# A change to a kernel

A Trainium2 kernel in Tile. Each change is traced through the code before it is run; then its result is given, and at the end why.

## The inputs

The reference program's inputs, by name, type and shape:

~~~text
x: float32 [4, 128, 96, 96]
L0_conv_in_proj_w: float32 [512, 32]
L0_conv_in_proj_b: float32 [512]
L0_conv_dw_w: float32 [256, 1, 5]
L0_conv_ssm_in_w: float32 [32, 256]
L0_conv_ssm_delta_w: float32 [32, 256]
L0_conv_ssm_delta_b: float32 [32]
L0_conv_ssm_b_w: float32 [32, 256]
L0_conv_ssm_b_b: float32 [32]
L0_conv_ssm_c_w: float32 [32, 256]
L0_conv_ssm_c_b: float32 [32]
L0_conv_ssm_d: float32 [32]
L0_conv_ssm_out_w: float32 [256, 32]
L0_conv_mix_w: float32 [256, 64]
L0_conv_mix_b: float32 [256]
L0_conv_out_proj_w: float32 [128, 256]
L0_conv_out_proj_b: float32 [128]
L0_conv_fuse_w: float32 [128, 512]
L0_conv_fuse_b: float32 [128]
~~~

## The kernel

This version passes the check below.

~~~python
from contextlib import ExitStack
import concourse.bass as bass
import concourse.tile as tile
from concourse import mybir
from concourse._compat import with_exitstack
from concourse.masks import make_identity
F32 = mybir.dt.float32
I32 = mybir.dt.int32
AF = mybir.ActivationFunctionType
ALU = mybir.AluOpType
P = 128
B, DIM, HH, WW = 4, 128, 96, 96
L = HH * WW
HID, MH, K = 256, 32, 5
GN_GROUPS, GN_EPS = 32, 1e-5
DMIN, DMAX = 0.999, 0.9999
MID, HALF = 0.99945, 0.00044998
PAD = K // 2
R = 4
LN = 16
NS = HH // LN
N = LN * WW // R
M = WW // R
LAG = 6
UB = 8
NP = NS * R
TURN = (1, 2, 3, 0)
@with_exitstack
def conv_preact_kernel(
    ctx: ExitStack,
    tc: tile.TileContext,
    xr: bass.AP,
    xs: bass.AP,
    small: bass.AP,
    fuse: bass.AP,
    main: bass.AP,
    out: bass.AP,
):
    nc = tc.nc
    wp = ctx.enter_context(tc.tile_pool(name="weights", bufs=1))
    big = ctx.enter_context(tc.tile_pool(name="big", bufs=1))
    sp = ctx.enter_context(tc.tile_pool(name="stats", bufs=2))
    ps = ctx.enter_context(tc.tile_pool(name="psum", bufs=1, space=bass.MemoryType.PSUM))
    dp = ctx.enter_context(tc.tile_pool(name="kept", bufs=1, space=bass.MemoryType.DRAM))
    acc = big.tile([P, HH, R, M], F32, name="acc")
    accf = acc.rearrange("p h r m -> p (h r m)")
    x_in = [big.tile([P, R, N + 1], F32, name=f"x_in{s}") for s in range(2)]
    phases = [
        (b, order, dirs)
        for b in range(B)
        for order, dirs in (("V", ((0, 2), (1, 3))), ("H", ((2, 0), (3, 1))))
    ]
    units = []
    for ph, (b, order, dirs) in enumerate(phases):
        for st in range(NS):
            for k, p in enumerate(TURN):
                for s in range(2):
                    units.append(
                        {
                            "b": b,
                            "order": order,
                            "lay": dirs[s][0],
                            "dir": dirs[s][1],
                            "st": st,
                            "step": ph * NS + st,
                            "p": p,
                            "s": s,
                            "end": k == R - 1,
                            "id": f"{ph}_{st}_{p}_{s}",
                        }
                    )
    NU = len(units)
    psum = ps.tile([P, 8, 512], F32, name="psum")
    SSM, TAPS, PROJ = 0, 0, (4, 5)
    FRONT = (7, 6, 2, 3)
    def bank(i):
        return psum[:, i, :]
    def mm(o, col, lhsT, rhs, start, stop):
        r = slice(32 * col, 32 * col + 32)
        nc.tensor.matmul(o[r, : rhs.shape[-1]], lhsT, rhs, start=start, stop=stop,
                         skip_group_check=True)
    gmeans = wp.tile([P, 2, P], F32, name="gmean")
    gmean = gmeans[:, 0, :]
    per = DIM // GN_GROUPS
    nc.gpsimd.memset(gmean, 1.0 / per)
    for base, step, mult in ((0, -per, 1), (per - 1, per, -1)):
        nc.gpsimd.affine_select(
            out=gmean,
            in_=gmean,
            compare_op=ALU.is_ge,
            fill=0.0,
            base=base,
            pattern=[[step, GN_GROUPS], [0, per]],
            channel_multiplier=mult,
        )
    for e in range(2):
        nc.gpsimd.tensor_copy(gmeans[:, 1, bass.ts(e, 64)], gmeans[:, 0, bass.ts(1 - e, 64)])
    gmask = wp.tile([P, 4], F32, name="gmask")
    nc.gpsimd.memset(gmask, 1.0)
    for base, step, mult in ((0, -MH, 1), (MH - 1, MH, -1)):
        nc.gpsimd.affine_select(
            out=gmask,
            in_=gmask,
            compare_op=ALU.is_ge,
            fill=0.0,
            base=base,
            pattern=[[step, 4]],
            channel_multiplier=mult,
        )
    SC = 384
    NSC = L // SC
    stats, free = {}, [FRONT[1]]
    def stats_of(b):
        if b not in stats:
            stats[b] = sp.tile([P, NSC, 6], F32, tag="bn", name=f"bn_{b}")
        return stats[b]
    def product(o, lhsT, rhs):
        for c in range(4):
            mm(o, c, lhsT[:, 32 * c : 32 * c + 32], rhs, True, True)
    def stats_first(b):
        mv = sp.tile([P, 2], F32, tag="mv", name=f"mv_{b}")
        nc.vector.bn_aggr(mv, stats[b].rearrange("p c s -> p (c s)"))
        yield
        pm = bank(free[0])
        product(pm[:, 0:1], gmean, mv[:, 0:1])
        mean = sp.tile([P, 1], F32, tag="mean", name=f"mean_{b}")
        nc.vector.tensor_copy(mean, pm[:, 0:1])
        dev = sp.tile([P, 1], F32, tag="dev", name=f"dev_{b}")
        nc.vector.tensor_sub(dev, mv[:, 0:1], mean)
        ex = sp.tile([P, 1], F32, tag="ex", name=f"ex_{b}")
        nc.vector.scalar_tensor_tensor(ex, dev, dev, mv[:, 1:2], ALU.mult, ALU.add)
        gm4 = sp.tile([P, 4], F32, tag="gm4", name=f"gm4_{b}")
        nc.vector.tensor_scalar_mul(gm4, gmask, mean)
        yield
        pv = bank(free[0])
        for e in range(2):
            product(pv[:, e : e + 1], gmeans[:, e, :], ex)
        var = sp.tile([P, 2], F32, tag="var", name=f"var_{b}")
        nc.vector.tensor_scalar_add(var, pv[:, 0:2], GN_EPS)
        inv = sp.tile([P, 2], F32, tag="inv", name=f"inv_{b}")
        std = sp.tile([P, 2], F32, tag="err", name="std")
        nc.scalar.activation(std, var, AF.Sqrt)
        nc.scalar.activation(first_table, std[:, 0:1], AF.Silu)
        nc.vector.reciprocal(inv, std)
        yield
        wns = sp.tile([P, 2, P], F32, tag="wn", name=f"wn_{b}")
        for e in range(2):
            nc.vector.tensor_scalar_mul(wns[:, e, :], w_in[:, e, :], inv[:, e : e + 1])
        wn = wns[:, 0, :]
        bn = sp.tile([P, 8], F32, tag="bnorm", name=f"bnorm_{b}")
        stats[b] = (wns, bn)
        yield
        pb = bank(free[0])
        product(pb[:, 0:4], wn, gm4)
        for g in range(4):
            for q in range(R):
                mm(pb[:, 4 + g : 5 + g], q, wn[0:32, 32 * g : 32 * g + 32], mean[0:32, :], True, True)
        nc.vector.tensor_sub(bn, b_in, pb[:, 0:8])
        nc.vector.tensor_scalar_mul(bn[:, 2:4], bn[:, 2:4], 0.5)
    def stats_finish(b):
        mv, mean, dev, ex, gm4, var, inv, err, wns, bn = (
            sp.tile([P] + shape, F32, tag=tag, name=f"{tag}_{b}")
            for tag, shape in (
                ("mv", [2]), ("mean", [1]), ("dev", [1]), ("ex", [1]), ("gm4", [4]), ("var", [2]),
                ("inv", [2]), ("err", [2]), ("wn", [2, P]), ("bnorm", [8]),
            )
        )
        wn, pm = wns[:, 0, :], bank(7)
        def newton():
            nc.gpsimd.tensor_mul(err, inv, inv)
            nc.gpsimd.tensor_mul(err, err, var)
            nc.gpsimd.tensor_scalar(err, err, -0.5, 1.5, ALU.mult, ALU.add)
            nc.gpsimd.tensor_mul(inv, inv, err)
        def gather():
            nc.vector.bn_aggr(mv, stats[b].rearrange("p c s -> p (c s)"))
        def means():
            product(pm[:, 0:1], gmean, mv[:, 0:1])
        def spreads():
            nc.vector.tensor_copy(mean, pm[:, 0:1])
            nc.gpsimd.tensor_sub(dev, mv[:, 0:1], mean)
            nc.gpsimd.tensor_mul(ex, dev, dev)
            nc.gpsimd.tensor_add(ex, ex, mv[:, 1:2])
            nc.gpsimd.tensor_scalar(gm4, gmask, mean, None, ALU.mult)
        def variances():
            for e in range(2):
                product(pm[:, e : e + 1], gmeans[:, e, :], ex)
        def guess():
            bits = inv.bitcast(I32)
            nc.vector.tensor_single_scalar(bits, var.bitcast(I32), 1, ALU.logical_shift_right)
            nc.vector.tensor_scalar(bits, bits, -1.0, float(0x5F3759DF), ALU.mult, ALU.add)
            newton()
        def scale_w():
            for e in range(2):
                nc.gpsimd.tensor_scalar(wns[:, e, :], w_in[:, e, :], inv[:, e : e + 1], None, ALU.mult)
        def biases():
            product(pm[:, 0:4], wn, gm4)
            for g in range(4):
                for q in range(R):
                    mm(pm[:, 4 + g : 5 + g], q, wn[0:32, 32 * g : 32 * g + 32], mean[0:32, :], True, True)
        def finish():
            nc.vector.tensor_sub(bn, b_in, pm[:, 0:8])
            nc.gpsimd.tensor_scalar(bn[:, 2:4], bn[:, 2:4], 0.5, None, ALU.mult)
            stats[b] = (wns, bn)
        return {
            (0, 0): gather,
            (1, 1): means,
            (1, 2): spreads,
            (2, 1): variances,
            (2, 2): lambda: nc.vector.tensor_scalar_add(var, pm[:, 0:2], GN_EPS),
            (3, 0): guess,
            (4, 0): newton,
            (5, 0): newton,
            (6, 0): scale_w,
            (7, 1): biases,
            (7, 2): finish,
        }
    def half(s):
        return slice(64 * s, 64 * s + 64)
    def fresh(step):
        return step * UB < NU and step % NS < NS // 2
    def load_front(step, s, r, q):
        if fresh(step):
            un = units[step * UB + s]
            nc.sync.dma_start(
                x_in[s][r, q, :], xs[un["b"], un["lay"], r, q, bass.ds(un["st"] * N, N + 1)]
            )
    def gate_at(un):
        return (un["p"] + PAD) % R, (un["p"] + PAD) // R
    def mirror(n):
        if n % NP < NP // 2:
            return None
        st, k = divmod(n % NP, R)
        return (NS - 1 - st) * R + TURN.index(R - 1 - TURN[k])
    def load_gate(i):
        if i < NU and mirror(i // 2) is None:
            un = units[i]
            q, _ = gate_at(un)
            nc.sync.dma_start(
                x_in[un["s"]][half(1 - un["s"]), q, :],
                xs[un["b"], un["lay"], half(1 - un["s"]), q, bass.ds(un["st"] * N, N + 1)],
            )
    def load(src, name, queue=nc.sync):
        t = wp.tile(list(src.shape), F32, tag=name, name=name)
        queue.dma_start(t, src)
        return t
    def load_x(chunks):
        for c, n in chunks:
            nc.sync.dma_start(accf[:, bass.ds(c * SC, n * SC)], xr[b0, :, bass.ds(c * SC, n * SC)])
            for e in range(c, c + n):
                nc.vector.bn_stats(stats_of(b0)[:, e, :], accf[:, bass.ts(e, SC)])
    rp = ctx.enter_context(tc.tile_pool(name="shared", bufs=1))
    def shared():
        return rp.tile([P, 16 * P], F32, tag="shared", name="shared")
    b0 = phases[0][0]
    mid = wp.tile([P, 1], F32, name="mid")
    nc.gpsimd.memset(mid, MID)
    first_table = wp.tile([P, 1], F32, name="first_table")
    nc.gpsimd.memset(first_table, 1.0)
    nc.scalar.activation(first_table, first_table, AF.Sqrt)
    w_small = load(small, "small", nc.scalar)
    load_x([(0, 1), (1, 1), (2, 1), (3, 2), (5, 2), (7, 3), (10, 4), (14, 4), (18, 4), (22, 2)])
    w_out_fuse = shared()
    nc.sync.dma_start(w_out_fuse[:, 0 : 2 * HID + 4 * P], fuse)
    w_main = load(main, "main")
    for s in range(2):
        load_front(0, s, half(s), slice(0, R))
    for i in range(UB):
        load_gate(i)
    w_dw = w_small[:, 0:64].rearrange("p (s g m) -> p s g m", s=2, g=4)
    b_in, w_tap, b_proj = w_small[:, 64:72], w_small[:, 72:77], w_small[:, 77:79]
    d_sb, b_mix, b_out, b_fuse = (w_small[:, a:b] for a, b in ((79, 80), (80, 82), (82, 83), (83, 84)))
    w_edge = w_small[:, 84:86]
    w_out = w_out_fuse[:, 0:HID]
    w_fuse = w_out_fuse[:, HID : HID + 4 * P].rearrange("p (d c) -> p d c", d=4)
    w_mix = w_out_fuse[:, HID + 4 * P : 2 * HID + 4 * P].rearrange("p (j c) -> p j c", j=2)
    w_of = w_out_fuse[:, 2 * HID + 4 * P :].rearrange("p (d j c) -> p d j c", d=4, j=2)
    w_in, w_proj = (
        w_main[:, bass.ts(e, HID)].rearrange("p (j c) -> p j c", j=2) for e in range(2)
    )
    w_so = w_main[:, bass.ts(2, HID)]
    def less_of(p):
        return 1 if p < 2 else 0
    def less_rows(s, p):
        low = 64 * ((less_of(p) + s + 1) % 2)
        return slice(low, low + 64)
    band = wp.tile([P, 2, R, 4, 32], F32, name="band")
    less = wp.tile([P, R, 4, 32], F32, name="less")
    w_fin = wp.tile([P, 4, 2, P], F32, name="w_fin")
    b_fin = wp.tile([P, 1], F32, name="b_fin")
    id32 = wp.tile([P, 32], F32, name="id32")
    ident = w_out_fuse[:, 2 * HID + 4 * P : 2 * HID + 5 * P]
    make_identity(nc, ident)
    for q in range(R):
        r = slice(32 * q, 32 * q + 32)
        nc.gpsimd.tensor_copy(id32[r, :], ident[r, r])
    for s in range(2):
        for p in range(R):
            for k in range(2):
                r, to = slice(0, P), band[:, s, p]
                if k == less_of(p):
                    r, to = less_rows(s, p), less[:, p]
                m = R * k - p + R - 1
                shape = [r.stop - r.start, 4, 32]
                nc.gpsimd.tensor_mul(
                    to[r],
                    id32[r].unsqueeze(1).broadcast_to(shape),
                    w_dw[r, s, :, m : m + 1].broadcast_to(shape),
                )
    nc.gpsimd.tensor_scalar_mul(b_proj[64:P, 0:1], b_proj[64:P, 0:1], 0.5)
    nc.gpsimd.tensor_scalar_mul(
        w_proj[:, :, 2 * MH : 3 * MH], w_proj[:, :, 2 * MH : 3 * MH], 0.5
    )
    wk = ctx.enter_context(tc.tile_pool(name="work", bufs=2))
    gates = [wk.tile([P, 2, 2, N], F32, tag=f"gate{e}", bufs=1, name=f"gate{e}") for e in range(2)]
    kept = [
        [dp.tile([P, 2, 2, N], F32, tag=f"kept{e}_{m}", name=f"kept{e}_{m}") for m in range(NP // 2)]
        for e in range(2)
    ]
    chunks = {}
    def chunks_of(t):
        un = units[min(2 * t, NU - 2)]
        st, k = divmod(t % NP, R)
        if t < LAG:
            return [(b0 + 1, t - 2)] if t > 1 else []
        if un["order"] == "V" and un["b"] + 1 < B and k > 1:
            return [(un["b"] + 1, 4 * st + 2 * (k - 2) + e) for e in range(2)]
        return []
    def load_chunks(t):
        ahead = chunks_of(t - 1) + chunks_of(t) + chunks_of(t + 1)
        for b, c in ahead if t > LAG + 1 else chunks_of(t):
            if (b, c) not in loaded and len(chunks) < 3:
                loaded.add((b, c))
                chunks[b, c] = wk.tile([P, SC], F32, tag="xs", bufs=3, name=f"xs_{b}_{c}")
                nc.sync.dma_start(chunks[b, c], xr[b, :, bass.ts(c, SC)])
    loaded = set()
    def stats_chunks(t):
        for b, c in chunks_of(t):
            nc.vector.bn_stats(stats_of(b)[:, c, :], chunks.pop((b, c)))
    sils = {}
    kept_sil = [
        [dp.tile([P, 2, 2, N + 1], F32, tag=f"sil{e}_{g}", name=f"sil{e}_{g}") for g in range(R)]
        for e in range(2)
    ]
    def front(i, banks):
        for _ in front_parts(i, banks):
            pass
    def front_parts(i, banks, half=False):
        step, g = divmod(i, R)
        if step * UB >= NU:
            return
        st = step % NS
        if st in (NS // 2, NS // 2 + 1):
            sils[step] = sils[step - 1 - 2 * (st - NS // 2)]
        elif st == NS - 1 and g < 3:
            load_silu(step, (g + 1,))
        elif g == 0 and fresh(step):
            sils[step] = wk.tile([P, 2, 2, 4, N + 1], F32, tag="sil", name=f"sil_{step}")
        if fresh(step):
            yield from compute_front(step, g, banks, half)
        if st == 0:
            for j in range(2):
                edges(step, g, j, nc.gpsimd)
        after_front(step, g)
    def edges(step, g, j, engine):
        sil = sils[step]
        if j == 0:
            for s in range(2):
                engine.memset(sil[64 * s : 64 * s + 64, s, 0, g, 0:1], 0.0)
        elif g < 2:
            engine.memset(sil[:, :, 1, g, 0:1], 0.0)
    def after_front(step, g):
        if step % NS == NS - 2:
            for s in range(2):
                load_front(step + 2, s, half(s), slice(g, g + 1))
        elif step % NS < NS - 2:
            for s in range(2):
                load_front(step + 1, s, slice(64 * s + 32, 64 * s + 64), slice(g, g + 1))
                if g == R - 1:
                    load_front(step + 1, s, slice(64 * s, 64 * s + 32), slice(0, R))
        if g == R - 1 and fresh(step):
            keep_lone(step)
        if step and step % NS == 0:
            keep_silu(step, g)
    def keep_silu(step, g):
        nc.sync.dma_start(kept_sil[step // NS % 2][g], sils[step][:, :, :, g, :])
    def load_silu(step, gs):
        if 0 in gs:
            sils[step] = wk.tile([P, 2, 2, 4, N + 1], F32, tag="sil", name=f"sil_{step}")
        for g in gs:
            nc.sync.dma_start(sils[step][:, :, :, g, :], kept_sil[step // NS % 2][g])
    def in_proj(step, g, s, j, bk):
        for c in range(4):
            in_proj_tile(step, g, s, j, bk, c)
    def in_proj_tile(step, g, s, j, bk, c):
        wn = stats[units[step * UB]["b"]][0]
        r = slice(64 * s + 32 * j, 64 * s + 32 * j + 32)
        m, q = (c, g) if j else (g, R - 1 - c if s else c)
        mm(bank(bk), c, wn[r, s, 32 * m : 32 * m + 32], x_in[s][r, q, :], True, True)
    def silu(step, g, s, j, bk):
        bn = stats[units[step * UB]["b"]][1]
        nc.scalar.activation(
            sils[step][:, s, j, g, :],
            bank(bk)[:, : N + 1],
            AF.Silu,
            bias=bn[:, 1:2] if j else bn[:, 4 + g : 5 + g],
        )
    def silu_both(step, g, j, b0):
        bn = stats[units[step * UB]["b"]][1]
        nc.scalar.activation(
            sils[step][:, :, j, g, :],
            psum[:, b0 : b0 + 2, : N + 1],
            AF.Silu,
            bias=bn[:, 1:2] if j else bn[:, 4 + g : 5 + g],
        )
    def compute_front(step, g, banks, half=False):
        parts = [(s, j) for s in range(2) for j in range(2)]
        for s, j in parts:
            in_proj(step, g, s, j, banks[2 * s + j])
        yield
        for s, j in parts:
            silu(step, g, s, j, banks[2 * s + j])
            if half and (s, j) == (0, 1):
                yield
    def gate(bi, s, j, to):
        un = units[bi]
        q, off = gate_at(un)
        r = slice(64 * (1 - s) + 32 * j, 64 * (1 - s) + 32 * j + 32)
        nc.tensor.matmul(bank(to)[:, :N], stats[un["b"]][0][r, s, :], x_in[s][r, q, off : off + N],
                         start=True, stop=True)
    def gate_tile(n, s, j, to, c):
        un = units[2 * n + s]
        q, off = gate_at(un)
        r = slice(64 * (1 - s) + 32 * j, 64 * (1 - s) + 32 * j + 32)
        mm(bank(to), c, stats[un["b"]][0][r, s, bass.ts(c, 32)], x_in[s][r, q, off : off + N],
           True, True)
    turning = (6, 0, 2)
    def ssm(bi, s):
        k = bi - NU + 8 + s
        return turning[k % 3] if bi >= NU - 8 else SSM + 2 * s
    def out_of(bi, s, j):
        z = tbs[bi]
        r = slice(64 * j + 32 * s, 64 * j + 32 * s + 32)
        nc.tensor.matmul(bank(ssm(bi, s) + j)[:, :N], w_so[r, bass.ts(j, P)], z[r, :],
                         start=(bi, s) not in seeded, stop=True, skip_group_check=True)
    def out_tile(bi, s, j, c):
        r = slice(64 * j + 32 * s, 64 * j + 32 * s + 32)
        mm(bank(ssm(bi, s) + j), c, w_so[r, bass.ds(j * P + 32 * c, 32)], tbs[bi][r, :], False, True)
    seeded = set()
    def under(bi, s):
        if bi + s == 0:
            return
        seeded.add((bi, s))
        nc.scalar.copy(psum[:, ssm(bi, s) : ssm(bi, s) + 2, :N], us[bi][:, s])
    def tanh_one(n, to, s, j, bk):
        bn = stats[units[2 * n]["b"]][1]
        nc.scalar.activation(
            to[:, s, j, :], bank(bk)[:, :N], AF.Tanh, bias=bn[:, 2 + j : 3 + j], scale=0.5
        )
    def tanh_into(n, to, j, source):
        bn = stats[units[2 * n]["b"]][1]
        nc.scalar.activation(to, source, AF.Tanh, bias=bn[:, 2 + j : 3 + j], scale=0.5)
    def keep(n):
        return kept[n // NP % 2][n % NP]
    old_gates = {}
    def tile_of(n):
        return gates[n % 2]
    def load_kept(n):
        m = mirror(n)
        if n % NP < 3 and 1 < n < NU // 2:
            nc.sync.dma_start(tile_of(n), kept[n // NP % 2][n % NP])
        if n < NU // 2 - R and m is not None:
            nc.sync.dma_start(tile_of(n), kept[n // NP % 2][m])
    def load_last(t):
        n = NU // 2 - R
        if t == n:
            lasts.append(wk.tile([P, 2, 2, 4, N + 1], F32, tag="sil", name="last_gates"))
        for e in ((0, 1), (), (2,), (3,))[t - n]:
            old_gates[n + e] = lasts[0][:, :, :, e, :N]
            nc.sync.dma_start(old_gates[n + e], kept[n // NP % 2][mirror(n + e)])
    lasts = []
    def gating(bi, s):
        v = units[bi + s]["v"] = us[bi][:, s]
        m = mirror(bi // 2)
        if m is None:
            g = tile_of(bi // 2)[:, s]
        else:
            g = old_gates.get(bi // 2, tile_of(bi // 2))[:, 1 - s, :, ::-1]
        pz = psum[:, ssm(bi, s) : ssm(bi, s) + 2, :N]
        if (bi, s) not in seeded:
            nc.vector.tensor_add(pz, pz, v)
        nc.vector.scalar_tensor_tensor(v, g, 1.0, pz, ALU.add, ALU.mult)
    us = {}
    def columns(step, sil, k):
        if fresh(step):
            return sil[..., k : k + N]
        return sil[..., 1 - k : 1 - k + N][..., ::-1]
    def blocks(step):
        return [sils[step][:, s if fresh(step) else 1 - s, 0] for s in range(2)]
    def conv(i, banks, alone=False):
        step, p = units[i]["step"], units[i]["p"]
        sil, k, b0 = blocks(step), less_of(p), min(banks)
        for s in range(2):
            for g in range(4):
                mm(bank(b0 + s), g, band[:, s, p, g, :], columns(step, sil[s][:, g, :], 1 - k),
                   True, alone)
    def alone(p):
        return p in (0, R - 1)
    edge_sil = [
        [dp.tile([4, 4, 32, N + 1], F32, tag=f"edge{e}_{st}", name=f"edge{e}_{st}") for st in range(NS // 2)]
        for e in range(2)
    ]
    lone = {}
    def edge_of(step):
        st = step % NS
        return edge_sil[step // NS % 2][st if fresh(step) else NS - 1 - st]
    def keep_lone(step):
        for e, r in enumerate((slice(96, P), slice(0, 32))):
            for s in range(2):
                nc.sync.dma_start(
                    edge_of(step)[2 * e + s].rearrange("g c n -> c g n"), sils[step][r, s, 0, :, :]
                )
    def load_lone(step):
        lone[step] = wk.tile([P, 4, N + 1], F32, tag="lone", bufs=1, name=f"lone_{step}")
        nc.sync.dma_start(lone[step], edge_of(step).rearrange("a g c n -> (g c) a n"))
    def add_lone(i, banks):
        step, p = units[i]["step"], units[i]["p"]
        k = less_of(p)
        if fresh(step):
            slots = lone[step][:, 0::3] if p else lone[step][:, 2:0:-1]
        else:
            slots = lone[step][:, 1:3] if p else lone[step][:, 3::-3]
        nc.vector.scalar_tensor_tensor(
            us[i][:, :, 0, :],
            columns(step, slots, k),
            w_edge[:, 1 - k : 2 - k],
            psum[:, banks[0] : banks[0] + 2, :N],
            ALU.mult,
            ALU.add,
        )
    def conv_less(i, banks, copy=True):
        step, p = units[i]["step"], units[i]["p"]
        sil, k, b0 = blocks(step), less_of(p), min(banks)
        for g in range(4):
            for s in range(2):
                r = less_rows(s, p)
                mm(bank(b0 + s), g, less[r, p, g, :], columns(step, sil[s][r, g, :], k),
                   False, True)
        if copy:
            copy_u(i, banks)
    def copy_u(i, banks):
        b0 = min(banks)
        if banks == PROJ:
            for s in range(2):
                nc.scalar.copy(us[i][:, s, 0, :], bank(b0 + s)[:, :N])
        else:
            nc.scalar.copy(us[i][:, :, 0, :], psum[:, b0 : b0 + 2, :N])
    def less_both(i, banks):
        step, p = units[i]["step"], units[i]["p"]
        sil, k = blocks(step), less_of(p)
        for g in range(4):
            for s in range(2):
                r = less_rows(s, p)
                mm(bank(banks[s]), g, less[r, p, g, :], columns(step, sil[s][r, g, :], k), False, True)
    def new_u(i):
        us[i] = wk.tile([P, 2, 2, N], F32, tag="u", bufs=LAG + 2, name=f"u_{units[i]['id']}")
    def taps(i, ks, first=None):
        un = units[i]
        step = un["step"]
        sil = sils[step][:, :, 1] if fresh(step) else sils[step][:, ::-1, 1, ::-1]
        part = psum[:, TAPS : TAPS + 2, :N]
        for k in ks:
            off, q = divmod(un["p"] + k, R)
            src = columns(step, sil[:, :, q, :], off)
            if k == 0 and first:
                first.tensor_scalar_mul(part, src, w_tap[:, 0:1])
            elif k == 0:
                nc.scalar.activation(part, src, AF.Copy, scale=w_tap[:, 0:1])
            else:
                nc.vector.scalar_tensor_tensor(
                    us[i][:, :, 1, :] if k == K - 1 else part,
                    src,
                    w_tap[:, k : k + 1],
                    part,
                    ALU.mult,
                    ALU.add,
                )
    scans, tbs, tms = {}, {}, {}
    qb, qc, qa, qs = (slice(MH * i, MH * (i + 1)) for i in range(4))
    def proj(i, banks, apart=False, between=None):
        step, p = units[i]["step"], units[i]["p"]
        if step not in scans:
            t0 = wk.tile([P, N, R], F32, tag="t0", name=f"t0_{step}")
            scans[step] = t0.rearrange("p n r -> p r n")
        ta = scans[step]
        tb = tbs[i] = wk.tile([P, N], F32, tag="t1", bufs=LAG + 1, name=f"t1_{units[i]['id']}")
        turns = [(e, j) for j in ((1, 0) if i else (0, 1)) for e in range(2)]
        apart = apart or not i
        for e, j in sorted(turns) if apart and i else turns:
            if i == 0 and (e, j) == (0, 0):
                first = front_parts(R, (5, 4, 2, 3), half=True)
                next(first)
                next(first)
                first_tap(2)
                for _ in first:
                    pass
            for c, cols in enumerate(((qb, qb, qa, qa), (qs, qs, qc, qc))[e]):
                first, end = (j == 0, j == 1) if apart else (j == 1, j == 0)
                mm(bank(banks[e]), c, w_proj[:, j, cols], us[i][:, c % 2, j, :], first, end)
        pa, pb = (bank(bk)[:, :N] for bk in banks)
        tm = tms[i] = wk.tile([P, N], F32, tag="tm", bufs=1, name=f"tm_{units[i]['id']}")
        nc.scalar.activation(tm, pa, AF.Tanh, bias=b_proj[:, 0:1])
        if between:
            between()
        nc.scalar.copy(tb[0:64, :], pb[0:64, :])
        by_scalar = i == NU - 2 or i > 2 * NP and i // 2 % NP == 7
        if by_scalar:
            nc.scalar.activation(
                ta[64:P, p, :], tm[64:P, :], AF.Identity, bias=mid[64:P, :], scale=HALF
            )
        nc.scalar.activation(tb[64:P, :], pb[64:P, :], AF.Tanh, bias=b_proj[64:P, 1:2])
        if not by_scalar:
            nc.gpsimd.tensor_scalar(*decay(i))
        nc.gpsimd.tensor_mul(ta[0:64, p, :], tb[0:64, :], tm[0:64, :])
    def decay(i):
        a = scans[units[i]["step"]][64:P, units[i]["p"], :]
        return (a, tms[i][64:P, :], HALF, MID, ALU.mult, ALU.add)
    def scale_s(i):
        s = tbs[i][0:64, :]
        nc.scalar.activation(s, s, AF.Copy, scale=d_sb[0:64, 0:1])
    def first_tap(i):
        if i < NU:
            taps(i, range(1))
    def scan(step, part):
        ta = scans[step]
        seq = ta.rearrange("p r n -> p (n r)")
        r = bass.ts(part, R * N // 2)
        if part:
            init = ta[64:P, R - 1, N // 2 - 1 : N // 2]
        elif units[step * UB]["st"] == 0:
            init = 0.0
        else:
            init = scans[step - 1][64:P, R - 1, N - 1 : N]
        nc.vector.tensor_tensor_scan(
            seq[64:P, r], seq[64:P, r], seq[0:64, r], init, ALU.mult, ALU.add
        )
    def outputs(i, copy=nc.gpsimd.tensor_copy, engine=nc.gpsimd, r=slice(0, N)):
        ta, tb, p = scans[units[i]["step"]], tbs[i], units[i]["p"]
        engine.tensor_mul(ta[0:64, p, r], tb[64:P, r], ta[64:P, p, r])
        engine.tensor_add(tb[0:64, r], ta[0:64, p, r], tb[0:64, r])
        if copy:
            copy(tb[64:P, :], tb[0:64, :])
    done, reload = [], []
    def send():
        for b, r in done:
            nc.sync.dma_start(out[b, :, r], accf[:, r])
            if b + 1 < B:
                reload.append((b + 1, r))
        done.clear()
    def accumulate(bu, bk, adder=nc.gpsimd, last=False):
        b, s, p, st = bu["b"], bu["s"], bu["p"], bu["st"]
        py = bank(bk)
        direct = last and (s == 1 or bu["order"] == "H")
        for j in range(2):
            for c in range(4):
                mm(py, c, w_fin[:, bu["dir"], j, 32 * c : 32 * c + 32], bu["v"][:, j, :],
                   j == 0, j == 1)
        y = py[:, :N]
        if not direct:
            ys = wk.tile([P, N], F32, tag="ys", bufs=4, name=f"ys_{bu['id']}")
            if s == 1 and bu["order"] == "H":
                nc.scalar.activation(ys, y, AF.Identity, bias=b_fin)
            else:
                nc.scalar.copy(ys, y)
            y = ys
        if s == 1:
            y, p, st = y[:, ::-1], R - 1 - p, NS - 1 - st
        if bu["order"] == "V":
            part = acc.rearrange("p (m q) r c -> p m q r c", q=R)[
                :, :, p, :, bass.ds(st * LN // R, LN // R)
            ]
            y = y.rearrange("p (c r m) -> p m r c", r=R, m=M)
        else:
            part = acc[:, bass.ts(st, LN), p, :]
            y = y.rearrange("p (h m) -> p h m", m=M)
        def add():
            if direct and s == 1 and bu["order"] == "H":
                adder.scalar_tensor_tensor(part, y, b_fin, part, ALU.add, ALU.add)
            else:
                adder.tensor_add(part, y, part)
            if bu["order"] == "H" and bu["st"] >= NS // 2 and bu["end"]:
                done.extend((b, bass.ts(2 * st + e, LN * WW // 2)) for e in range(2))
        return add
    later = {}
    def piece(t, place):
        later.pop((t % NP, place), lambda: None)()
    waiting, held = [], []
    def recurrence(t):
        i, k = 2 * t, t % R
        if k < 2 and 0 <= t // R - 1 < NU // UB:
            scan(t // R - 1, k)
        if 0 <= i - 10 < NU:
            outputs(i - 10)
    def head_banks(t):
        return PROJ if t % 2 or t >= LAG else FRONT[1::-1]
    early = [None]
    def pair(t):
        i = 2 * t
        banks = head_banks(t)
        if t == R:
            load_lone(1)
        if t:
            new_u(i)
            taps(i, range(1, K))
            conv(i, banks)
            conv_less(i, banks, False)
            for s in range(2):
                nc.vector.tensor_copy(us[i][:, s, 0, :], bank(min(banks) + s)[:, :N])
            first_tap(i + 2)
            front(t + R, FRONT if banks == PROJ else (5, 4, 2, 3))
        recurrence(t)
        stats_chunks(t)
        if t == 2:
            keep_lone(0)
        load_chunks(t + 2)
        proj(i, banks)
        n, s = divmod(t, 2)
        if s == 0:
            early[0] = tile_of(n) if n < 2 else shared()[:, : 4 * N].rearrange(
                "p (s j n) -> p s j n", s=2, j=2
            )
        for j in range(2):
            gate(2 * n, s, j, 2 + j)
        for j in range(2):
            tanh_one(n, early[0], s, j, 2 + j)
        load_gate(2 * n + s + UB)
        if s:
            nc.sync.dma_start(kept[0][n], early[0])
        if t > 0:
            s = tbs[i - 2][0:64, :]
            nc.gpsimd.tensor_scalar(s, s, d_sb[0:64, 0:1], None, ALU.mult)
    def pair_on(t):
        i, k, n, end = 2 * t, t % R, t - LAG, NU // 2
        bi, last = 2 * n, t == end - 1
        late = n > 1 and (n - 1) % (NP * 2) == 0
        un = units[i]
        single = alone(un["p"])
        step, g = divmod(t + R, R)
        fronted, gated = fresh(step), None
        if mirror(n + 1) is None and (n + 1) % NP > 2:
            gated = n + 1
            to = tile_of(gated)
        elif t % NP in (17, 18, 19) and t + LAG + 1 < end:
            gated = t + LAG + 1
            shift = t % NP - 17
            if shift == 0:
                early[0] = shared()[:, : 5 * N].rearrange("p (e n) -> p e n", n=N)
            to = early[0]
        banks, w = (PROJ, FRONT[:2]) if fronted else ((6, 7), PROJ)
        adder = (nc.vector, True) if last else ()
        front(t + R, FRONT)
        if k == 0 and un["st"] == NS // 2:
            lone[un["step"]] = lone[un["step"] - 1]
        elif k == 0:
            load_lone(un["step"])
        if not fronted:
            under(bi, 1)
        if t < end - 2:
            send()
        if len(reload) == 4 and (k == 1 or late):
            for b, r in reload:
                nc.sync.dma_start(accf[:, r], xr[b, :, r])
            reload.clear()
        new_u(i)
        taps(i, range(1, K))
        conv(i, banks, single)
        if single:
            add_lone(i, banks)
        recurrence(t)
        piece(t, 0)
        if single:
            stats_chunks(t)
        if t + 2 < end:
            load_chunks(t + 2)
        if fronted:
            under(bi, 1)
            under(bi, 0)
        for add in held:
            add()
        held.clear()
        def add_next(bk):
            if n:
                add = accumulate(waiting.pop(0), bk, *adder)
                held.append(add) if late or k == R - 1 and not last else add()
        add_next(w[0])
        if not fronted:
            if not single:
                conv_less(i, banks, False)
            under(bi, 0)
            if not single:
                copy_u(i, banks)
        add_next(w[1])
        if fronted:
            if not single:
                conv_less(i, banks)
            if t % NP == 20:
                scale_s(i - 4)
            scale_s(i - 2)
        def gate_of(s, j, bk):
            if gated is not None:
                gate(2 * gated, s, j, bk)
        gate_of(1, 1, 4)
        out_of(bi, 0, 0)
        out_of(bi, 0, 1)
        out_of(bi, 1, 1)
        gate_of(1, 0, 7)
        gate_of(0, 0, 6)
        out_of(bi, 1, 0)
        gate_of(0, 1, 5)
        piece(t, 1)
        for s in range(2):
            gating(bi, s)
            if s == 0 and gated is not None:
                for x, y in ((1, 4), (0, 5)):
                    if gated % NP > 2:
                        tanh_one(gated, to, x, 1, y)
                    else:
                        spot = to[:, (1 - x - shift) % 5]
                        tanh_into(gated, spot, 1, bank(y)[:, :N])
                        nc.sync.dma_start(keep(gated)[:, x, 1], spot)
        piece(t, 2)
        first_tap(i + 2)
        if gated is not None:
            if gated % NP > 2:
                both = to[:, :, 0]
            else:
                spot = 2 - shift
                both = to[:, spot : spot + 2]
            tanh_into(gated, both, 0, psum[:, 6:8, :N])
        if un["order"] == "V" and un["b"] + 1 < B and un["st"] == NS - 1 and k == R - 1:
            later.update(stats_finish(un["b"] + 1))
        if gated is not None:
            for s in range(2):
                load_gate(2 * gated + s + UB)
        if t % NP in (14, 15, 16, 17):
            for s in range(2):
                load_gate(2 * (t + 10) + s)
        if gated is not None:
            if gated % NP > 2:
                nc.sync.dma_start(keep(gated), to)
            else:
                nc.sync.dma_start(keep(gated)[:, :, 0], both)
        load_kept(n + 2)
        if last:
            for s in range(2):
                under(bi + 2, s)
            outputs(i - 8, None)
        proj(i, PROJ, not fronted)
        if not late:
            for add in held:
                add()
            held.clear()
        if not fronted and (t % NP != 19 or t + R >= end):
            scale_s(i - 2)
        waiting.extend(units[bi : bi + 2])
        if t >= end - 4:
            load_last(t)
        if not fronted and step % NS == NS - 2 and g == R - 1:
            load_silu(step + 1, (0,))
        if n % (NP * 2) == 0:
            send()
    def tail():
        first, end = NU // 2 - LAG, NU // 2
        wait = []
        def ssm_out(n):
            for s in range(2):
                for j in range(2):
                    out_of(2 * n, s, j)
        def z_copy(n):
            nc.scalar.copy(tbs[2 * n][64:P, :], tbs[2 * n][0:64, :])
        def gate_units(n):
            for s in range(2):
                gating(2 * n, s)
                under(2 * n + 2, s)
        def product(n, s, bk):
            if s == 0:
                accumulate(units[2 * n], bk)()
            else:
                wait.append(accumulate(units[2 * n + 1], bk, nc.vector, True))
        def add():
            wait.pop(0)()
            send()
        z_copy(first + 1)
        ssm_out(first)
        gate_units(first)
        adds = [accumulate(waiting.pop(0), bk) for bk in (4, 5)]
        scale_s(NU - 2)
        for part in range(2):
            scan(NU // UB - 1, part)
            outputs(2 * first + 4, None, r=bass.ts(part, N // 2))
        ssm_out(first + 1)
        outputs(2 * first + 8, None)
        for held_add in adds:
            held_add()
        gate_units(first + 1)
        outputs(2 * first + 6, None, nc.vector)
        outputs(2 * first + 10, None)
        product(first, 0, 4)
        product(first, 1, 5)
        z_copy(first + 2)
        product(first + 1, 0, 4)
        add()
        ssm_out(first + 2)
        for n in range(first + 2, end - 1):
            gate_units(n)
            z_copy(n + 1)
            product(n - 1, 1, 5)
            add()
            product(n, 0, 4)
            ssm_out(n + 1)
        last = 2 * (end - 1)
        half = N // 2
        for s in range(2):
            bu = units[last + s]
            v = us[last][:, s]
            g = old_gates[last // 2][:, 1 - s, :, ::-1]
            for e in range(2):
                r = bass.ts(e, half)
                pz = psum[:, ssm(last, s) : ssm(last, s) + 2, r]
                nc.vector.scalar_tensor_tensor(v[:, :, r], g[:, :, r], 1.0, pz, ALU.add, ALU.mult)
        spots = iter((5, 4, 2, 3, 7, 6))
        for i, s, e in ((-2, 1, 0), (-1, 0, 0), (-1, 0, 1), (-2, 1, 1), (-1, 1, 0), (-1, 1, 1)):
            i += NU // 2
            bu = units[2 * i + s]
            r = bass.ts(e, half)
            py = bank(next(spots))
            for j in range(2):
                for c in range(4):
                    mm(py, c, w_fin[:, bu["dir"], j, 32 * c : 32 * c + 32], us[2 * i][:, s, j, r],
                       j == 0, j == 1)
            y = py[:, :half]
            lines = bu["st"] * LN + e * LN // 2
            if s:
                lines = HH - lines - LN // 2
                y = y[:, ::-1]
            part = acc[:, bass.ds(lines, LN // 2), R - 1 - bu["p"] if s else bu["p"], :]
            y = y.rearrange("p (h m) -> p h m", m=M)
            if s == 0:
                nc.vector.tensor_add(part, y, part)
            else:
                nc.vector.scalar_tensor_tensor(part, y, b_fin, part, ALU.add, ALU.add)
            if bu["end"]:
                region = bass.ds(lines * WW, LN // 2 * WW)
                nc.sync.dma_start(out[bu["b"], :, region], accf[:, region])
    def start():
        def filler(n):
            nc.tensor.matmul(
                bank(7)[:, :n], accf[:, bass.ds(10 * SC, P)], accf[:, bass.ds(10 * SC, n)],
                start=True, stop=True,
            )
        def outer(d, i, copy):
            for j in range(2):
                nc.tensor.matmul(
                    bank(i)[:, bass.ts(j, P)], w_out[:, bass.ts(j, P)], w_fuse[:, d, :],
                    start=True, stop=True,
                )
            copy(w_of[:, d].rearrange("p j c -> p (j c)"), bank(i)[:, : 2 * P])
        def inner(ds, i):
            for n, (d, j) in enumerate((d, j) for d in ds for j in range(2)):
                nc.tensor.matmul(
                    bank(i)[:, bass.ts(n, P)], w_mix[:, j, :], w_of[:, d, j, :],
                    start=True, stop=True,
                )
            to = w_fin[:, ds[0] : ds[-1] + 1].rearrange("p d j c -> p (d j c)")
            nc.vector.tensor_scalar_mul(to, bank(i), 0.5)
        pieces = stats_first(b0)
        for n in (512, 512, 512):
            filler(n)
        next(pieces)
        for n in (512, 512, 512, 512):
            filler(n)
        next(pieces)
        outer(0, 0, nc.scalar.copy)
        outer(1, 1, nc.scalar.copy)
        next(pieces)
        outer(2, 4, nc.scalar.copy)
        next(pieces)
        outer(3, 5, nc.vector.tensor_copy)
        filler(128)
        for _ in pieces:
            pass
        sils[0] = wk.tile([P, 2, 2, 4, N + 1], F32, tag="sil", name="sil_0")
        banks = ((2, 3), (6, 7), (0, 1), (4, 5)), ((2, 3), (6, 7), (4, 5), (2, 3))
        def burst(j, g):
            for s in range(2):
                in_proj(0, g, s, j, banks[j][TURN.index(g) if j else g][s])
        def silus(j, g):
            for s in range(2):
                silu(0, g, s, j, banks[j][TURN.index(g) if j else g][s])
            edges(0, g, j, nc.vector)
        def load_rows(j, r):
            for s in range(2):
                load_front(1, s, slice(64 * s + 32 * j, 64 * s + 32 * j + 32), r)
        for g in range(R):
            burst(0, g)
        silus(0, 0)
        burst(1, TURN[0])
        silus(0, 1)
        burst(1, TURN[1])
        silus(0, 2)
        inner((0, 1), 0)
        inner((2, 3), 1)
        for w in (w_of, w_fuse):
            for e in (2, 1):
                nc.gpsimd.tensor_add(w[:, 0:e], w[:, 0:e], w[:, e : 2 * e])
        load_rows(0, slice(0, R))
        load_rows(1, slice(TURN[0], TURN[0] + 1))
        silus(0, 3)
        new_u(0)
        burst(1, TURN[2])
        silus(1, TURN[0])
        taps(0, (0,), nc.vector)
        burst(1, TURN[3])
        load_rows(1, slice(TURN[1], R))
        load_rows(1, slice(0, TURN[0]))
        silus(1, TURN[1])
        taps(0, (1,))
        conv(0, head_banks(0))
        silus(1, TURN[2])
        taps(0, (2,))
        silus(1, TURN[3])
        conv_less(0, head_banks(0))
        taps(0, (3, 4))
        for g in range(R):
            keep_silu(0, g)
        pf = bank(3)
        terms = [(w_of[:, 0, j, :], b_mix[:, j : j + 1]) for j in range(2)] + [(w_fuse[:, 0, :], b_out)]
        for i, (lhsT, rhs) in enumerate(terms):
            nc.tensor.matmul(pf[:, 0:1], lhsT, rhs, start=(i == 0), stop=(i == len(terms) - 1))
        nc.scalar.activation(b_fin, pf[:, 0:1], AF.Identity, bias=b_fuse)
    with tc.manual_schedule(
        engines={
            nc.tensor.engine, nc.vector.engine, nc.scalar.engine, nc.gpsimd.engine, nc.sync.engine
        }
    ):
        start()
        for t in range(LAG):
            pair(t)
        for t in range(LAG, NU // 2):
            pair_on(t)
        tail()
_NAMES = ["xr", "xs", "small", "fuse", "main"]
def kernel(**inputs):
    import numpy as np
    import concourse.bacc as bacc
    from concourse.bass_utils import run_bass_kernel_spmd
    v = {k.removeprefix("L0_conv_"): np.asarray(a) for k, a in inputs.items()}
    x = v["x"]
    def halves(wT):
        return wT.reshape(2, P, -1).transpose(1, 0, 2)
    seq_h = x.reshape(B, DIM, L)
    seq_v = x.transpose(0, 1, 3, 2).reshape(B, DIM, L)
    seqs = np.stack([seq_v, seq_v[:, :, ::-1], seq_h, seq_h[:, :, ::-1]], axis=1)
    seqs[:, 1::2] = np.roll(seqs[:, 1::2], 64, axis=2)
    seqs = np.pad(seqs, ((0, 0), (0, 0), (0, 0), (PAD, PAD)))
    dw = np.pad(v["dw_w"].reshape(HID, K)[:P].reshape(4, 32, K), ((0, 0), (0, 0), (R - 1, R)))
    bb, cb, db = v["ssm_b_b"], v["ssm_c_b"], v["ssm_delta_b"]
    mix = np.zeros((P, 2, P), np.float32)
    for g in range(4):
        r = slice((g % 2) * 64, (g % 2) * 64 + 64)
        mix[r, g // 2, r] = v["mix_w"][g * 64 : (g + 1) * 64, :]
    w_in = v["in_proj_w"].reshape(4, P, 32).transpose(0, 2, 1).reshape(P, P)
    small = [
        np.stack([dw[..., q : q + 8] for q in range(R)])
        .transpose(0, 2, 1, 3)[[[0, 3], [1, 2], [2, 1], [3, 0]]]
        .transpose(0, 2, 1, 3, 4),
        v["in_proj_b"].reshape(4, P).T,
        np.tile(v["in_proj_b"][:P].reshape(4, 32).T, (R, 1)),
        v["dw_w"].reshape(HID, K)[P:],
        np.concatenate([bb, bb, db, db]),
        np.concatenate([cb, cb, cb, cb]),
        np.tile(v["ssm_d"], 4),
        v["mix_b"].reshape(2, P).T,
        v["out_proj_b"],
        v["fuse_b"],
        v["dw_w"].reshape(HID, K)[:P, [K - 1, 0]],
    ]
    fuse = [v["out_proj_w"], v["fuse_w"].reshape(DIM, 4, DIM).transpose(2, 1, 0), mix]
    main = [
        w_in,
        np.roll(w_in, 64, axis=0),
        halves(
            np.concatenate(
                [v["ssm_b_w"], v["ssm_c_w"], v["ssm_delta_w"], v["ssm_in_w"]], axis=0
            ).T
        ),
        np.tile(v["ssm_out_w"].T, (4, 1)),
    ]
    laid = {
        "xr": x.reshape(B, DIM, HH, M, R).transpose(0, 1, 2, 4, 3).reshape(B, DIM, L),
        "xs": seqs.reshape(B, 4, DIM, L // R + 1, R).transpose(0, 1, 2, 4, 3),
    }
    for name, parts in (("small", small), ("fuse", fuse), ("main", main)):
        laid[name] = np.concatenate([a.reshape(P, -1) for a in parts], axis=1)
    nc = bacc.Bacc(
        "TRN2", target_bir_lowering=False, num_devices=1, dynamic_dma_scratch_size=512
    )
    arrays, args = {}, []
    for name in _NAMES:
        a = np.ascontiguousarray(laid[name])
        arrays[f"in_{name}"] = a
        args.append(
            nc.dram_tensor(
                f"in_{name}", a.shape, mybir.dt.from_np(a.dtype), kind="ExternalInput"
            ).ap()
        )
    res = nc.dram_tensor("out_0", (B, DIM, L), F32, kind="ExternalOutput").ap()
    with tile.TileContext(nc) as tc:
        conv_preact_kernel(tc, *args, res)
    r = run_bass_kernel_spmd(nc, [arrays], core_ids=[0])
    y = r.results[0]["out_0"].reshape(B, DIM, HH, R, M)
    return np.ascontiguousarray(y.transpose(0, 1, 2, 4, 3)).reshape(B, DIM, HH, WW)
~~~

## The check

Each version is built for the chip and then run in the instruction-level simulator with its race detector on. The run must end, and the outputs must be finite and agree with the reference within bounds. A version can fail by a data race, a semaphore race, a deadlock, NaN or inf, wrong values, a read of memory that it has not written, or a refusal by the build. The simulator fills memory that was never written with NaN and refuses most reads of bytes that still belong to an earlier tile. Tile gives a tile its slot at its first write; tiles of one tag take their slots in the order in which the code first writes them, while other ready work may be reordered; a deadlock over slots is found when the kernel is built. The race detector takes semaphore waits and drains, with what follows from them, as order. Queue order serves between TensorE's matmuls and transposes, except in the row-tile case below; on another engine it does not order a compute instruction's write after an earlier compute instruction's read, whatever the distance. It also counts as data races, when nothing orders them, two engines on one PSUM bank and 32-partition quadrant, reads included; two matmuls from different row tiles of one tiling mode into one bank and quadrant; and two Pool instructions in which different Q7 cores both read or both write the same 16 partitions, the cores being counted from each operand's start partition. A wait on an engine's compute instruction covers its earlier compute instructions. Most reads of SBUF or PSUM bytes last written under another tensor's name are refused, padding included.

## Change 1, to the kernel above

~~~diff
--- before.py
+++ after.py
@@ -42,8 +42,8 @@
     sp = ctx.enter_context(tc.tile_pool(name="stats", bufs=2))
     ps = ctx.enter_context(tc.tile_pool(name="psum", bufs=1, space=bass.MemoryType.PSUM))
     dp = ctx.enter_context(tc.tile_pool(name="kept", bufs=1, space=bass.MemoryType.DRAM))
-    acc = big.tile([P, HH, R, M], F32, name="acc")
-    accf = acc.rearrange("p h r m -> p (h r m)")
+    acc = big.tile([P, R, HH, M], F32, name="acc")
+    accf = acc.rearrange("p r h m -> p (r h m)")
     x_in = [big.tile([P, R, N + 1], F32, name=f"x_in{s}") for s in range(2)]
     phases = [
         (b, order, dirs)
@@ -650,11 +650,14 @@
         if copy:
             copy(tb[64:P, :], tb[0:64, :])
     done, reload = [], []
+    def planes(t, at):
+        r, lines = at
+        return t.rearrange("p (r h m) -> p r h m", r=R, m=M)[:, r, lines, :]
     def send():
-        for b, r in done:
-            nc.sync.dma_start(out[b, :, r], accf[:, r])
+        for b, at in done:
+            nc.sync.dma_start(planes(out[b], at), planes(accf, at))
             if b + 1 < B:
-                reload.append((b + 1, r))
+                reload.append((b + 1, at))
         done.clear()
     def accumulate(bu, bk, adder=nc.gpsimd, last=False):
         b, s, p, st = bu["b"], bu["s"], bu["p"], bu["st"]
@@ -675,20 +678,27 @@
         if s == 1:
             y, p, st = y[:, ::-1], R - 1 - p, NS - 1 - st
         if bu["order"] == "V":
-            part = acc.rearrange("p (m q) r c -> p m q r c", q=R)[
+            part = acc.rearrange("p r (m q) c -> p m q r c", q=R)[
                 :, :, p, :, bass.ds(st * LN // R, LN // R)
             ]
             y = y.rearrange("p (c r m) -> p m r c", r=R, m=M)
         else:
-            part = acc[:, bass.ts(st, LN), p, :]
+            part = acc[:, p, bass.ts(st, LN), :]
             y = y.rearrange("p (h m) -> p h m", m=M)
         def add():
             if direct and s == 1 and bu["order"] == "H":
                 adder.scalar_tensor_tensor(part, y, b_fin, part, ALU.add, ALU.add)
             else:
                 adder.tensor_add(part, y, part)
-            if bu["order"] == "H" and bu["st"] >= NS // 2 and bu["end"]:
-                done.extend((b, bass.ts(2 * st + e, LN * WW // 2)) for e in range(2))
+            k = TURN.index(bu["p"])
+            if bu["order"] == "H" and bu["st"] >= NS // 2:
+                lines = bass.ts(st, LN)
+                if b + 1 == B and bu["st"] == NS - 1 and k > 1:
+                    done.append((b, (slice(p, p + 1), lines)))
+                elif k == 1:
+                    done.append((b, (slice(1, 3), lines)))
+                elif k == 3:
+                    done.append((b, (slice(0, R, 3), lines)))
         return add
     later = {}
     def piece(t, place):
@@ -764,12 +774,12 @@
             load_lone(un["step"])
         if not fronted:
             under(bi, 1)
+        if k in (1, 3) or late:
+            for b, at in reload:
+                nc.sync.dma_start(planes(accf, at), planes(xr[b], at))
+            reload.clear()
         if t < end - 2:
             send()
-        if len(reload) == 4 and (k == 1 or late):
-            for b, r in reload:
-                nc.sync.dma_start(accf[:, r], xr[b, :, r])
-            reload.clear()
         new_u(i)
         taps(i, range(1, K))
         conv(i, banks, single)
@@ -942,15 +952,20 @@
             if s:
                 lines = HH - lines - LN // 2
                 y = y[:, ::-1]
-            part = acc[:, bass.ds(lines, LN // 2), R - 1 - bu["p"] if s else bu["p"], :]
+            r = R - 1 - bu["p"] if s else bu["p"]
+            part = acc[:, r, bass.ds(lines, LN // 2), :]
             y = y.rearrange("p (h m) -> p h m", m=M)
             if s == 0:
                 nc.vector.tensor_add(part, y, part)
             else:
                 nc.vector.scalar_tensor_tensor(part, y, b_fin, part, ALU.add, ALU.add)
-            if bu["end"]:
-                region = bass.ds(lines * WW, LN // 2 * WW)
-                nc.sync.dma_start(out[bu["b"], :, region], accf[:, region])
+            if s and bu["end"]:
+                at = slice(r, r + 1), bass.ds(lines, LN // 2)
+            elif e:
+                at = slice(r, r + 1), bass.ts(NS - 1 - bu["st"] if s else bu["st"], LN)
+            else:
+                continue
+            nc.sync.dma_start(planes(out[bu["b"]], at), planes(accf, at))
     def start():
         def filler(n):
             nc.tensor.matmul(
@@ -1096,7 +1111,7 @@
         np.tile(v["ssm_out_w"].T, (4, 1)),
     ]
     laid = {
-        "xr": x.reshape(B, DIM, HH, M, R).transpose(0, 1, 2, 4, 3).reshape(B, DIM, L),
+        "xr": x.reshape(B, DIM, HH, M, R).transpose(0, 1, 4, 2, 3).reshape(B, DIM, L),
         "xs": seqs.reshape(B, 4, DIM, L // R + 1, R).transpose(0, 1, 2, 4, 3),
     }
     for name, parts in (("small", small), ("fuse", fuse), ("main", main)):
@@ -1117,5 +1132,5 @@
     with tile.TileContext(nc) as tc:
         conv_preact_kernel(tc, *args, res)
     r = run_bass_kernel_spmd(nc, [arrays], core_ids=[0])
-    y = r.results[0]["out_0"].reshape(B, DIM, HH, R, M)
-    return np.ascontiguousarray(y.transpose(0, 1, 2, 4, 3)).reshape(B, DIM, HH, WW)
+    y = r.results[0]["out_0"].reshape(B, DIM, R, HH, M)
+    return np.ascontiguousarray(y.transpose(0, 1, 3, 4, 2)).reshape(B, DIM, HH, WW)
~~~

### Trace

**Step 1. The hunks in order.**
- `acc` becomes `[P, R, HH, M]` and `accf` flattens as `(r h m)`. It is still 9216 floats per partition.
- `planes(t, at)` is new. `done` and `reload` now hold `(b, (plane slice, line slice))`, and `send()` uses `planes` on `out[b]` and `accf`.
- `accumulate`: the V and H views of `acc` are rewritten, and the `done` condition goes by `k = TURN.index(bu["p"])`.
- `pair_on`: the reload moves before `send()`, runs at `k in (1, 3) or late`, and drops `len(reload) == 4`.
- `tail`: `part` and the final output DMAs are rewritten.
- Host: `xr` and the returned array change to the layout `r, h, m`.

**Step 2. V view.** A V sequence index is `w*96 + h`, and its phase is `h % 4`. With `y` as `(c r m)`, column `w = 4c + r` and line `h = 4m + q`. The new view takes `r`, `h = 4m + p`, and `c` from `st*4` for 4 columns. Shapes are `[P, 24, 4, 4]` on both sides, and free strides on `acc` are 96, 2304, 1, which stays inside 9216. The mapping holds, and `adder.tensor_add` keeps three free dimensions.

**Step 3. H view and host.** The index is `h*96 + w` with phase `w % 4`, so plane `p`, lines `st*16..+16` and 24 columns match `(h m)`. The host writes `xr` as `(r, h, m)` by `transpose(0, 1, 4, 2, 3)` from `(h, m, r)`. On return, `(r, h, m)` transposed by `(0, 1, 3, 4, 2)` gives `(h, m, r)`. `bn_stats` chunks of 384 only permute the 9216 elements, so `bn_aggr` sees the same set. Nothing wrong in layout.

**Step 4. Is `planes` legal?** `accf` splits to `p r h m`. `slice(0, R, 3)` picks planes 0 and 3, the same stepped form as `lone[step][:, 0::3]`. The partition stays dimension 0, and in a `done` entry each plane contributes one run of 384 floats (1536 B). Both sides have equal shapes. The DMA is SBUF to DRAM or back, which is allowed.

**Step 5. Which planes are final at which `k`?** Forward `s = 0` visits planes 1, 2, 3, 0. Reverse `s = 1` visits `R - 1 - p`, that is 2, 1, 0, 3. After `k = 1` both have covered {1, 2}; after `k = 3`, also {0, 3}. For `st = 3`, the forward unit owns lines block 3, to which reverse contributed at its `st = 2`. The `done` entries name data that is final.

**Step 6. Could a reload overtake a send, or come after the next batch's first add?** A pair's adds run at `n = pair + 1`, with `t = n + 6`. For a pair with `k = 1`, `t % 4 = 0`: `done` is filled there, `send()` runs at `t % 4 = 1`, and the reload runs at `t % 4 = 3`. For `k = 3` the add is at `t % 4 = 2`, the send at 3, the reload at the next 1. Last pair of batch 0 is 47: added at `n = 48`, `t = 54`, and sent by the closing `if n % (NP * 2) == 0: send()`. At `n = 49`, `late` is true, so the whole `reload` list is issued before `add_next` for pair 48, the first V pair of batch 1. Tile orders the reload write after the send's read of the same bytes, so the DMA queue's own lack of completion order does not matter.

**Step 7. Held adds.** At `t % 4 = 3` (except in the last step, `t = 191`) or `late`, adds are postponed but executed in list order, before the next step's `add_next`. `done` is filled inside `add`, so it follows them. This suspicion is answered by `for add in held: add()`.

**Step 8. Tail, by numbers.** `NU = 384`, `end = 192`, `first = 186`. The final phase is pairs 168..191, and stage 5 is pairs 188..191 with `k` 0..3.
- Pair 183 (`st` 3, `k` 3) is added at `t = 190`, where `t < end - 2` is false. Its entries remain in `done` until the tail's first `add()`.
- Pair 185 (`st` 4, `k` 1) is added by `held_add()`; `done` gets planes 1:3.
- `product(187, 0, 4)` adds and puts planes 0, 3 of block 4 in `done`; the following `add()` for (186, 1) sends all of it.
- Loop `n = 188`: `add()` handles (187, 1), which queues planes 0, 3 of block 1 and sends them. Then `product(188, 0)`, `k = 0`, queues nothing.
- `n = 189`: `add()` handles (188, 1). Then `product(189, 0)`, `k = 1`, queues planes 1:3 of block 5.
- `n = 190`: `add()` handles (189, 1), queues planes 1:3 of block 0, and `send()` issues both. Then `product(190, 0, 4)` runs with `p = 3`, `k = 2`, `b + 1 == B`, `st == 5`. It takes the new branch `done.append((b, (slice(p, p + 1), lines)))`: plane 3, lines 80..95.

**Step 9. Who sends that last entry?** `send()` is called in `add()` inside the tail and in `pair_on`. `for n in range(first + 2, end - 1)` ends with `n = 190`, and `product(n, 0, 4)` comes after that trip's `add()`. The rest of `tail` contains only direct `nc.sync.dma_start` calls. These are, by `(i, s, e)`:
- (-2, 1, 0): not the end unit, `e = 0`, `continue`.
- (-1, 0, 0): `s = 0`, `e = 0`, `continue`.
- (-1, 0, 1): `r = 0`, block 5, plane 0.
- (-2, 1, 1): `r = 0`, block `NS - 1 - 5 = 0`, plane 0.
- (-1, 1, 0): `r = 3`, lines 8..15.
- (-1, 1, 1): `r = 3`, lines 0..7.

None writes plane 3 of lines 80..95. In the former code the DMA at `bu["end"]` for pair 191, `s = 0`, sent all four planes of those lines, which covered pair 190 as well.

**Step 10. Does any other DMA reach those bytes?** Block 5 of batch 3 receives planes 1:3 (step 8) and plane 0 (step 9). For pair 191, `s = 0`, the `k > 1` branch would queue plane 0 of block 5, but pair 191 never passes through `accumulate`. So `out[3, :, plane 3, 80:96, :]` is never written: 128 × 16 × 24 floats.

**Step 11. Remaining tail accesses.** The plane 0 sends come after both halves are added, and half-plane sends of plane 3 follow their own adds. Tile tracks the read after the write. PSUM banks and tags are unchanged.

**Step 12. Weighing.** Layout, reload order and operand legality hold. One omission is certain on every schedule: the last `done` entry is left in the list. It causes no wait and no on-chip read, so the build and run should finish. The output's unwritten part would keep the simulator's NaN fill and fail the finiteness test. Were the output buffer cleared beforehand, the failure would instead be wrong values; the printed lines do not show such clearing. The forecast is NaN in the output.

Verdict before the run: it produces NaN or inf (chance of passing: 4 in 100).

### Result

The version produced NaN or inf.

~~~text
output 0 (4, 128, 96, 96): relative error nan (under 2e-2 is asked for); farthest at (3, 0, 80, 3): nan for 0.8780983686447144; 49152 of 4718592 elements are not finite
~~~

## Trying a fix

Steps 8 to 10 found it: the 49152 non-finite elements are their 128 × 16 × 24 floats, and (3, 0, 80, 3) is plane 3 of line 80 in batch 3. A repair has to send that last `done` entry after `product(190, 0, 4)` has queued it.

~~~diff
--- before.py
+++ after.py
@@ -928,4 +928,5 @@
             product(n, 0, 4)
             ssm_out(n + 1)
+        send()
         last = 2 * (end - 1)
         half = N // 2
~~~

The new `send()` runs after the last trip's `product(n, 0, 4)`, so plane 3 of lines 80 to 95 goes out after its Pool add, which Tile makes the DMA wait for. The list then holds only that entry, and batch 3 adds nothing to `reload`. No tile or bank is added. The later direct DMAs cover other planes or lines. The remaining risk is a value error or race elsewhere that the NaN hid. Chance of passing: 93 in 100.

The patched version passed the check.

The run confirms that one `send()` after the loop supplies the missing region, with every output finite and within bounds; the patched version was not run on a chip. The patch cures the fault. It gives up no part of the change, and the added output DMA comes after the add that makes its data final. No other printed place leaves an entry in `done`. The other hunks passed together, none tested alone.

## Why change 1 failed

The deciding rule comes from the code and the check's stated fill: an entry in `done` reaches `out` only through a later `send()`, and bytes of `out` that no DMA writes keep the NaN fill. In the kernel before change 1, the DMAs under `if bu["end"]:` for pair 191, `s = 0`, sent all four planes of those lines. A chip would be harmed too: by the code, no instruction writes that part of the result (not run).

The trace in hindsight. Steps 8 to 10 decided it and hold: the last `send()` comes before the last append, and the four direct DMAs (two of the six loop trips `continue`) miss that region. The doubt left in step 12, whether the output buffer is cleared beforehand, is settled for the simulator: it was not. The layout, the reload order and the legality of `slice(0, R, 3)` are supported by the patched version, which keeps them and passes; that settles nothing about a chip.

To carry over. When a change makes output DMAs cover smaller regions and queues them for a later flush, list every region of the last stage with the DMA that writes it, and check that a flush follows the last append in the epilogue.
